# A change to a kernel

A Trainium2 kernel in raw Bass for eight cores. Each change is traced through the code before it is run; then its result is given, and at the end why.

## The inputs

The reference program's inputs, by name, type and shape, before any split over the cores:

~~~text
r_num_features: float32 [2048, 13]
r_cat_features: int32 [2048, 26]
L0_rec_W_num: float32 [13, 64]
L0_rec_b_num: float32 [13, 64]
L0_rec_cat_tables: float32 [26, 1250, 64]
L0_rec_W_Q: float32 [3, 64, 64]
L0_rec_W_K: float32 [3, 64, 64]
L0_rec_W_V: float32 [3, 64, 64]
L0_rec_W_O: float32 [3, 64, 64]
L0_rec_W_Res: float32 [3, 64, 64]
L0_rec_W_final: float32 [1, 2496]
L0_rec_b_final: float32 [1]
~~~

## The kernel

This version passes the check below. Parts that the changes do not touch are left out, as marked.

~~~python
from contextlib import ExitStack
# ... lines 2 to 8 stand in the diff
ACT = mybir.ActivationFunctionType
AX = mybir.AxisListType.X
B, NUM_NUM, NUM_CAT, VOCAB = 2048, 13, 26, 1250
E, L, H = 64, 3, 2
F = NUM_NUM + NUM_CAT
D = E // H
SCALE = float(D) ** -0.5
P = 128
CORES = 8
PER_CORE = B // CORES
J = 3
T = 2
G = 2
TOK = J * F
QROWS = T * F
GROUP = T * J
GROUPS = -(-PER_CORE // GROUP)
CHUNKS = -(-GROUPS // G)
NT = G * T
COLS = CHUNKS * NT
CAT_ROWS = J * NUM_CAT
NUM_ROWS = J * NUM_NUM
PARTS = -(-GROUPS * J // P)
ROWS = -(-GROUPS * J // PARTS)
AHEAD, PAST = 3, 4
STEPS = range(-AHEAD, CHUNKS + PAST)
def groups_in(c):
    return min(G, GROUPS - c * G)
def recsys_attention(nc, num, cat, tables, w_key, w_val, wres_t, w_fin, b_fin, out):
    with ExitStack() as ctx:
        def sb(name, shape, dt=F32):
            return ctx.enter_context(nc.sbuf_tensor(name, shape, dt))
        def bank(name):
            return ctx.enter_context(nc.psum_tensor(name, [P, 512], F32))
        def sem(name):
            return ctx.enter_context(nc.semaphore(name))
        def each_layer(name, layers=L):
            return [sem(f"{name}{n}") for n in range(layers)]
        key_in = sb("key_in", [E, L, T + 1, E])
        wk_sb, wq_sb = key_in[:, :, 0:T, :], key_in[:, :, T, :]
        val_in = sb("val_in", [E, L, T + 1, E])
        wv_sb, wo_sb = val_in[:, :, 0:T, :], val_in[:, :, T, :]
        key_w = sb("key_w", [P, L, H, T, E])
        val_w = sb("val_w", [P, L - 1, T, H, E])
        res_w = sb("res_w", [P, L - 1, T, E])
        fin_in = sb("fin_in", [E, F + T * E])
        fin_w, wres_sb = fin_in[:, 0:F], fin_in[:, F:]
# ... lines 56 to 65 stand in the diff
        halves = sb("halves", [P, T])
        cat_sb = sb("cat_sb", [CAT_ROWS, COLS + 1], I32)
        cat_all = sb("cat_all", [CAT_ROWS, COLS + 1])
        cat_f, base_f = cat_all[:, 0:COLS], cat_all[:, COLS:]
        neg_f = sb("neg_f", [CAT_ROWS, COLS])
        row_sb = sb("row_sb", [CAT_ROWS, COLS], U32)
        num_in = sb("num_in", [G * NUM_ROWS, CHUNKS * T + 2 * E])
        num_sb, num_w, num_b = num_in[:, 0:CHUNKS * T], num_in[:, CHUNKS * T:CHUNKS * T + E], num_in[:, CHUNKS * T + E:]
# ... lines 74 to 83 stand in the diff
        top = [sb(f"top{n}", [QROWS, G, J, H]) for n in range(L)]
        den = [sb(f"den{n}", [QROWS, G, H, J]) for n in range(L)]
        inv = [sb(f"inv{n}", [QROWS, G, H, J]) for n in range(L)]
        mix = [sb(f"mix{n}", [TOK, G * H, J, T, F]) for n in range(L - 1)]
        worth = sb("worth", [QROWS, H, G, J, F])
        gain = sb("gain", [QROWS, H, G, J, F])
        skip = sb("skip", [P, G, J, F])
        num_h = sb("num_h", [QROWS, H, G, J])
        part_h = sb("part_h", [QROWS, H, G, J])
        partial = sb("partial", [QROWS, CHUNKS * G, J])
        partial_skip = sb("partial_skip", [P, CHUNKS * G, J])
        z, size, ez, y = [sb(name, [ROWS, PARTS * T]) for name in ("z", "size", "ez", "y")]
        ps_key, ps_s, ps_t = bank("ps_key"), bank("ps_s"), bank("ps_t")
        ps_val, ps_worth = bank("ps_val"), bank("ps_worth")
        ps_y = [bank(f"ps_y{n}") for n in range(L - 1)]
        ps_x = bank("ps_x")
        kq_loaded = sem("kq_loaded")
        vo_loaded = sem("vo_loaded")
        res_loaded = sem("res_loaded")
        num_loaded = sem("num_loaded")
        fin_loaded = sem("fin_loaded")
        cat_loaded = sem("cat_loaded")
        res_zeroed = sem("res_zeroed")
        blank = sem("blank")
        masks_made = sem("masks_made")
        key_prod = sem("key_prod")
        val_prod = sem("val_prod")
        out_prod = sem("out_prod")
        mixed_kept = sem("mixed_kept")
# ... lines 113 to 128 stand in the diff
        val_ready = each_layer("val_ready")
        s_done = each_layer("s_done")
        top_ready = each_layer("top_ready")
        sub_ready = each_layer("sub_ready")
        exp_ready = each_layer("exp_ready")
        den_ready = each_layer("den_ready")
        inv_ready = each_layer("inv_ready")
        p_ready = each_layer("p_ready", L - 1)
        t_done = each_layer("t_done", L - 1)
        mix_ready = each_layer("mix_ready", L - 1)
        y_done = each_layer("y_done", L - 1)
        gain_ready = sem("gain_ready")
        skip_ready = sem("skip_ready")
        skip_summed = sem("skip_summed")
        num_done = sem("num_done")
        part_done = sem("part_done")
        fin_done = sem("fin_done")
        z_done = sem("z_done")
        e_done = sem("e_done")
        y_step = sem("y_step")
        written = sem("written")
# ... lines 150 to 160 stand in the diff
                sp.dma_start(cat_sb[:], cat).then_inc(cat_loaded, 16)
                sp.dma_start(val_in[:], w_val).then_inc(vo_loaded, 16)
                sp.dma_start(fin_in[:], w_fin).then_inc(fin_loaded, 16)
                sp.wait_ge(res_zeroed, 1)
                for t in range(T):
                    sp.dma_start(res_w[E * t:E * (t + 1), :, t, :], wres_t.rearrange("l i o -> i l o")).then_inc(res_loaded, 16)
                sp.wait_ge(y_step, 6)
                sp.dma_start(out, y[:]).then_inc(written, 16)
                sp.wait_ge(written, 16)
            @block.gpsimd
            def _(pool):
                def gather(c, ns):
                    for n in ns:
                        if n < groups_in(c) * T:
# ... lines 175 to 178 left out
                def multiply_numbers(c):
                    if c:
                        pool.wait_ge(num_ready, c)
                    nc.gpsimd.tensor_tensor(
                        tok_mul[:], num_w.unsqueeze(1).to_broadcast([G * NUM_ROWS, T, E]),
                        num_sb[:, c * T:(c + 1) * T].unsqueeze(2).to_broadcast([G * NUM_ROWS, T, E]),
                        ALU.mult).then_inc(mul_done, 1)
                def add_bias(c):
                    pool.wait_ge(mul_done, c + 1)
                    if c >= 2:
                        pool.wait_ge(x_turned, c - 1)
# ... lines 190 to 201 stand in the diff
                    pool.wait_ge(exp_ready[last_l], c + 1)
                    if c:
                        pool.wait_ge(num_done, c)
                    ng = groups_in(c)
                    nc.gpsimd.tensor_tensor(gain[:, :, 0:ng].rearrange("p h g j k -> p h g (j k)"),
                                            probs[last_l][:, 0:ng].rearrange("p g h j k -> p h g (j k)"),
                                            worth[:, :, 0:ng].rearrange("p h g j k -> p h g (j k)"), ALU.mult).then_inc(gain_ready, 1)
                nc.gpsimd.memset(res_w[:], 0.0).then_inc(res_zeroed, 1)
                nc.gpsimd.memset(ident[:], 0.0)
                nc.gpsimd.memset(same[:], 1.0).then_inc(blank, 1)
                pool.wait_ge(blank, 1)
                nc.gpsimd.affine_select(out=ident[:], in_=ident[:], compare_op=ALU.not_equal, fill=1.0, base=0,
                                        pattern=[[-1, P]], channel_multiplier=1)
                nc.gpsimd.affine_select(out=same[:], in_=same[:], compare_op=ALU.is_ge, fill=0.0, base=0,
                                        pattern=[[-F, J]], channel_multiplier=1).then_inc(blank, 1)
# ... lines 217 to 224 stand in the diff
                pool.wait_ge(num_loaded, 16)
                multiply_numbers(0)
                add_bias(0)
                gather(1, range(NT // 2))
                for i in STEPS:
                    ahead3, ahead2, ahead1, this, past1, past2, past3, past4 = chunks_at(i)
                    if ahead3:
                        if ahead3 >= 2:
                            pool.wait_ge(x_turned, ahead3 - 1)
                        gather(ahead3, range(NT // 2, NT))
# ... lines 235 to 239 left out
                    if ahead3 is not None and ahead3 >= 2:
                        pool.wait_ge(x_turned, ahead3 - 1)
                        gather(ahead3, range(NT // 2))
                    if past2 is not None:
                        multiply_worth(past2)
                for k in range(2):
                    pool.wait_ge(gathered[k], 16 * T * sum(groups_in(c) for c in range(k, CHUNKS, 2)))
            @block.tensor
            def _(pe):
                def turn(c):
                    ng = groups_in(c)
# ... lines 251 to 286 stand in the diff
                        for h in range(H):
                            k = (g * H + h) * P
                            last = nc.tensor.transpose(ps_t[0:TOK, k:k + QROWS], probs[n][:, g, h, :, :].rearrange("p j k -> p (j k)"),
                                                       ident[0:QROWS, 0:QROWS])
                    last.then_inc(t_done[n], 1)
                def score(n, c):
                    for g in range(groups_in(c)):
                        for j in range(J):
                            k = (g * J + j) * H * F
                            last = nc.tensor.matmul(ps_s[0:QROWS, k:k + H * F], x_diag[n][:, g, j, :, :].rearrange("p t q -> p (t q)"),
                                                    keys[n][:, g, j, :, :].rearrange("p h k -> p (h k)"),
                                                    start=True, stop=True, skip_group_check=True)
# ... lines 299 to 305 stand in the diff
                            for t in range(T):
                                last = nc.tensor.matmul(ps_y[n][E * t:E * (t + 1), g * TOK:(g + 1) * TOK], vals[n][:, g, t, h, :],
                                                        mix[n][:, g * H + h, :, t, :],
                                                        start=False, stop=(h == H - 1), skip_group_check=True)
                    last.then_inc(y_done[n], 1)
                def wait(s, count):
                    if count > 0:
                        pe.wait_ge(s, count)
                pe.wait_ge(kq_loaded, 16)
                for h, ps in enumerate((ps_key, ps_t)):
                    rows = slice(D * h, D * (h + 1))
                    for n in range(L):
                        last = nc.tensor.matmul(ps[:, n * E:(n + 1) * E], wk_sb[rows, n, :, :].rearrange("o t i -> o (t i)"),
                                                wq_sb[rows, n, :], start=True, stop=True, skip_group_check=True)
                    last.then_inc(key_prod, 1)
                pe.wait_ge(vo_loaded, 16)
                for h, ps in enumerate((ps_val, ps_worth)):
                    rows = slice(D * h, D * (h + 1))
                    for n in range(L - 1):
                        nc.tensor.matmul(ps[:, n * E:(n + 1) * E], wv_sb[rows, n, :, :].rearrange("o t i -> o (t i)"),
                                         wo_sb[rows, n, :], start=True, stop=True, skip_group_check=True)
                    nc.tensor.matmul(ps[0:E, (L - 1) * E:L * E], wo_sb[rows, L - 1, :], wv_sb[rows, L - 1, 0, :],
                                     start=True, stop=True, skip_group_check=True).then_inc(val_prod, 1)
                pe.wait_ge(masks_made, 1)
                turn(0)
                pe.wait_ge(fin_loaded, 16 * 2)
                pe.wait_ge(mixed_kept, 1)
                for h in range(H):
                    nc.tensor.matmul(ps_s[:, h * F:(h + 1) * F], mixed_w[:, h, :, :].rearrange("e t i -> e (t i)"), fin_w,
# ... lines 335 to 341 stand in the diff
                    if past2 is not None:
                        wait(*turned_taken)
                        pe.wait_ge(p_ready[1], past2 + 1)
# ... lines 345 to 366 stand in the diff
                    if past2 is not None:
                        pe.wait_ge(val_ready[1], past2 + 1)
# ... lines 369 to 388 stand in the diff
                        wait(*turned_taken)
                        pe.wait_ge(p_ready[0], this + 1)
                        turn_probs(0, this)
                        turned_taken = (mix_ready[0], this + 1)
                    if past1 is not None:
# ... lines 394 to 411 stand in the diff
                        pe.wait_ge(val_ready[0], this + 1)
# ... lines 413 to 460 stand in the diff
                    copy(keys[n][:, 0:ng].rearrange("p g j h k -> p h (g j) k"),
                         ps_key[:, 0:H * G * TOK].rearrange("p (h n k) -> p h n k", h=H, k=F)[:, :, 0:ng * J]).then_inc(key_ready[n], 1)
                def take_values(n, c):
                    ng = groups_in(c)
                    act.wait_ge(val_done[n], c + 1)
                    copy(vals[n][:, 0:ng].rearrange("p g t h e -> p (g t h e)"), ps_val[0:TOK, 0:ng * T * H * E]).then_inc(val_ready[n], 1)
                def take_worth(c):
                    ng = groups_in(c)
                    act.wait_ge(val_done[last_l], c + 1)
                    if c:
                        act.wait_ge(gain_ready, c)
                    copy(worth[:, :, 0:ng].rearrange("p h g j k -> p h (g j k)"),
                         ps_worth[0:QROWS, 0:H * G * TOK].rearrange("p (h x) -> p h x", h=H)[:, :, 0:ng * TOK]).then_inc(val_ready[last_l], 1)
                def spread(n, c, js=range(J)):
                    k = groups_in(c) * H
                    act.wait_ge(t_done[n], c + 1)
                    for j in js:
                        last = nc.scalar.activation(mix[n][:, 0:k, j, :, :].rearrange("p n t q -> p n (t q)"), mix_t[:, 0:k, 0:QROWS],
                                                    ACT.Copy, scale=same[0:TOK, j:j + 1])
                    if j == J - 1:
                        last.then_inc(mix_ready[n], 1)
                def exponentials(n, c):
                    ng = groups_in(c)
                    act.wait_ge(sub_ready[n], c + 1)
                    nc.scalar.activation(probs[n][:, 0:ng], probs[n][:, 0:ng], ACT.Exp, scale=SCALE).then_inc(exp_ready[n], 1)
# ... lines 486 to 502 stand in the diff
                        take_keys(0, this)
# ... lines 504 to 530 stand in the diff
                        spread(0, this, (0,))
                    if past1 is not None:
                        exponentials(1, past1)
# ... lines 534 to 540 stand in the diff
            def _(dve):
                def sums(n, c):
                    ng = groups_in(c)
                    dve.wait_ge(exp_ready[n], c + 1)
                    nc.vector.tensor_reduce(den[n][:, 0:ng], probs[n][:, 0:ng], AX, ALU.add).then_inc(den_ready[n], 1)
                def invert(n, c):
                    ng = groups_in(c)
                    dve.wait_ge(den_ready[n], c + 1)
                    nc.vector.reciprocal(inv[n][:, 0:ng], den[n][:, 0:ng]).then_inc(inv_ready[n], 1)
                def probabilities(n, c):
                    k = groups_in(c) * H * J
                    dve.wait_ge(inv_ready[n], c + 1)
                    whole = probs[n][:].rearrange("p g h j k -> p (g h j) k")[:, 0:k]
                    nc.vector.tensor_tensor(whole, whole,
                                            inv[n][:].rearrange("p g h j -> p (g h j)")[:, 0:k].unsqueeze(2).to_broadcast([QROWS, k, F]),
                                            ALU.mult).then_inc(p_ready[n], 1)
                def maxima(n, c):
                    dve.wait_ge(s_done[n], c + 1)
                    for g in range(groups_in(c)):
                        nc.vector.tensor_reduce(top[n][:, g].rearrange("p j h -> p (j h)"),
                                                ps_s[0:QROWS, g * J * H * F:(g + 1) * J * H * F].rearrange("p (r k) -> p r k", k=F),
                                                AX, ALU.max).then_inc(top_ready[n], 1)
                def subtract(n, c):
                    for g in range(groups_in(c)):
                        dve.wait_ge(top_ready[n], c * G + (g + 1))
                        last = nc.vector.tensor_tensor(
                            probs[n][:, g].rearrange("p h j k -> p j h k"),
# ... lines 568 to 582 stand in the diff
                    nc.vector.tensor_reduce(partial_skip[:, c * G:c * G + ng, :].rearrange("p g j -> p (g j)"),
                                            skip[:, 0:ng].rearrange("p g j f -> p (g j) f"), AX, ALU.add).then_inc(skip_summed, 1)
                def head_logits(c):
                    ng = groups_in(c)
                    dve.wait_ge(gain_ready, c + 1)
                    nc.vector.tensor_reduce(num_h[:, :, 0:ng], gain[:, :, 0:ng], AX, ALU.add).then_inc(num_done, 1)
                def head_means(c):
                    ng = groups_in(c)
                    dve.wait_ge(inv_ready[last_l], c + 1)
                    dve.wait_ge(num_done, c + 1)
                    nc.vector.tensor_tensor(part_h[:, :, 0:ng], num_h[:, :, 0:ng], inv[last_l][:, 0:ng].rearrange("p g h j -> p h g j"),
                                            ALU.mult).then_inc(part_done, 1)
                def add_heads(c):
                    ng = groups_in(c)
# ... lines 597 to 604 stand in the diff
                nc.vector.tensor_scalar(neg_f[:], cat_f, 0.0, float(VOCAB), ALU.is_lt, ALU.mult).then_inc(idx_step, 1)
                dve.wait_ge(idx_step, 2)
                nc.vector.tensor_tensor(neg_f[:], cat_f, neg_f[:], ALU.add).then_inc(idx_step, 1)
                dve.wait_ge(idx_step, 3)
# ... lines 609 to 616 stand in the diff
                    dve.wait_ge(key_prod, h + 1)
                    for t in range(T):
                        half = slice(E * t, E * (t + 1))
                        last = nc.vector.tensor_copy(key_w[half, :, h, t, :], ps[half, 0:L * E].rearrange("p (n x) -> p n x", n=L))
                    last.then_inc(key_kept, 1)
                for h, ps in enumerate((ps_val, ps_worth)):
                    dve.wait_ge(val_prod, h + 1)
                    for t in range(T):
                        half = slice(E * t, E * (t + 1))
                        last = nc.vector.tensor_copy(val_w[half, :, t, h, :], ps[half, 0:(L - 1) * E].rearrange("p (n x) -> p n x", n=L - 1))
                    last.then_inc(val_kept, 1)
# ... lines 628 to 646 stand in the diff
                        head_logits(past4)
                    if past2 is not None:
                        sums(1, past2)
                        invert(1, past2)
                        probabilities(1, past2)
                    if past3 is not None:
# ... lines 653 to 659 stand in the diff
                    if past3 is not None:
                        skip_logits(past3)
                    if this is not None:
                        maxima(0, this)
                        subtract(0, this)
                    if past4 is not None:
                        add_heads(past4)
                    if past3 is not None:
                        sums(2, past3)
                    if this is not None:
# ... lines 670 to 683 stand in the diff
                dve.wait_ge(y_step, 1)
                nc.vector.scalar_tensor_tensor(out=size[:], in0=z[:], scalar=-1.0, in1=z[:], op0=ALU.mult, op1=ALU.max).then_inc(y_step, 1)
                dve.wait_ge(e_done, 1)
                nc.vector.tensor_scalar(y[:], ez[:], 1.0, None, ALU.add).then_inc(y_step, 1)
                nc.vector.scalar_tensor_tensor(out=z[:], in0=z[:], scalar=0.0, in1=ez[:], op0=ALU.is_ge,
                                               op1=ALU.max).then_inc(y_step, 1)
                dve.wait_ge(y_step, 3)
                nc.vector.reciprocal(size[:], y[:]).then_inc(y_step, 1)
                dve.wait_ge(y_step, 5)
                nc.vector.tensor_tensor(y[:], z[:], size[:], ALU.mult).then_inc(y_step, 1)
def kernel(**inputs):
# ... lines 695 to 701 left out
    def by_number(x):
        return np.ascontiguousarray(x[order].reshape(CHUNKS, G, T, J, NUM_NUM).transpose(1, 4, 3, 0, 2).reshape(G * NUM_ROWS, CHUNKS * T))
    fin = a["W_final"].reshape(F, E)
    shared = {
# ... lines 706 to 708 left out
        "wres_t": a["W_Res"][:L - 1].transpose(0, 2, 1),
        "w_fin": np.concatenate([fin[NUM_NUM:].T, fin[:NUM_NUM].T] + [a["W_Res"][L - 1]] * T, axis=1),
        "b_fin": np.repeat(a["b_final"][None], ROWS, axis=0),
# ... lines 712 to 715 left out
    num_weights = np.concatenate([num_weights] * G)
    cores = []
    for c in range(CORES):
        mine = slice(c * PER_CORE, (c + 1) * PER_CORE)
# ... lines 720 to 722 left out
    args = [nc.dram_tensor(f"in_{name}", x.shape, mybir.dt.from_np(x.dtype), kind="ExternalInput").ap() for name, x in cores[0].items()]
    args.append(nc.dram_tensor("out_y", (ROWS, PARTS * T), F32, kind="ExternalOutput").ap())
    recsys_attention(nc, *args)
    r = run(nc, [{f"in_{k}": v for k, v in x.items()} for x in cores], core_ids=list(range(CORES)))
    def in_order(y):
        rows = np.asarray(y).reshape(ROWS, PARTS, T).transpose(1, 0, 2).reshape(-1, T)[:GROUPS * J]
        return rows.reshape(GROUPS, J, T).transpose(0, 2, 1).reshape(-1)[:PER_CORE]
    return np.ascontiguousarray(np.concatenate([in_order(x["out_y"]) for x in r.results]))
~~~

## The check

Each version is built for the chip and then run in the instruction-level simulator with its race detector on. The run must end, and the outputs must be finite and agree with the reference within bounds. A version can fail by a data race, a semaphore race, a deadlock, NaN or inf, wrong values, a read of memory that it has not written, or a refusal by the build. The simulator fills memory that was never written with NaN and refuses most reads of bytes that still belong to an earlier tile.

## Change 1, to the kernel above

~~~diff
--- before.py
+++ after.py
@@ -2,7 +2,6 @@
 import concourse.bass as bass
 from concourse import mybir
 F32 = mybir.dt.float32
-F32R = mybir.dt.float32r
 I32 = mybir.dt.int32
 U32 = mybir.dt.uint32
 ALU = mybir.AluOpType
@@ -56,10 +55,6 @@
         mixed_w = sb("mixed_w", [E, H, T, E])
         out_w = sb("out_w", [P, H, T, F])
         skip_w = sb("skip_w", [P, F])
-        key_parts = [sb(f"key_{part}", [P, L, H, T, E], F32R) for part in ("hi", "lo")]
-        val_parts = [sb(f"val_{part}", [P, L - 1, T, H, E], F32R) for part in ("hi", "lo")]
-        res_parts = [sb(f"res_{part}", [P, L - 1, T, E], F32R) for part in ("hi", "lo")]
-        out_parts = [sb(f"out_{part}", [P, H, T, F], F32R) for part in ("hi", "lo")]
         fin_b = sb("fin_b", [ROWS, 1])
         ident = sb("ident", [P, P])
         same = sb("same", [P, J])
@@ -74,10 +69,8 @@
         tok_cat = sb("tok_cat", [CAT_ROWS, CHUNKS, G, T, E])
         tok_num = sb("tok_num", [G * NUM_ROWS, 2, T, E])
         tok_mul = sb("tok_mul", [G * NUM_ROWS, T, E])
-        x_hi = [sb(f"x_hi{n}", [P, G, TOK], F32R) for n in range(L)]
-        x_lo = [sb(f"x_lo{n}", [P, G, TOK], F32R) for n in range(L)]
+        x = [sb(f"x{n}", [P, G, J, F]) for n in range(L)]
         x_diag = [sb(f"x_diag{n}", [P, G, J, T, F]) for n in range(L)]
-        x_end = sb("x_end", [P, G, J, F])
         keys = [sb(f"keys{n}", [P, G, J, H, F]) for n in range(L)]
         vals = [sb(f"vals{n}", [TOK, G, T, H, E]) for n in range(L - 1)]
         probs = [sb(f"probs{n}", [QROWS, G, H, J, F]) for n in range(L)]
@@ -113,16 +106,14 @@
         key_kept = sem("key_kept")
         val_kept = sem("val_kept")
         out_kept = sem("out_kept")
-        hi_made = sem("hi_made")
-        parts_made = sem("parts_made")
         idx_step = sem("idx_step")
         mul_done = sem("mul_done")
         num_ready = sem("num_ready")
         gathered = [sem(f"gathered{k}") for k in range(2)]
         x_turned = sem("x_turned")
-        hi_ready = each_layer("hi_ready")
-        lo_ready = each_layer("lo_ready")
-        diag_ready = each_layer("diag_ready")
+        x_ready = each_layer("x_ready")
+        upper_ready = each_layer("upper_ready")
+        lower_ready = each_layer("lower_ready")
         key_done = each_layer("key_done")
         key_ready = each_layer("key_ready")
         val_done = each_layer("val_done")
@@ -150,11 +141,15 @@
         tab_rows = tables.rearrange("c v e -> (c v) e")
         mix_t = ps_t[0:TOK, :].rearrange("p (n q) -> p n q", q=P)
         last_l = L - 1
-        KEYS_MADE, VALS_MADE, RES_MADE, OUT_MADE = 1, 2, 3, 4
         def chunks_at(i):
             return [i - lag if 0 <= i - lag < CHUNKS else None for lag in range(-AHEAD, PAST + 1)]
-        def even(ng):
-            return ng * TOK + ng * TOK % 2
+        half_rows = [slice(E * t, E * (t + 1)) for t in range(T)]
+        def new_tokens(n, ng, rows):
+            if n:
+                return ps_y[n - 1][rows, 0:ng * TOK].rearrange("p (g j f) -> p g j f", g=ng, j=J)
+            return ps_x[rows, 0:ng * TOK].rearrange("p (g f j) -> p g j f", g=ng, j=J)
+        def flat_tokens(n, ng):
+            return x[n][:, 0:ng].rearrange("p g j f -> p (g j f)")
         with nc.Block() as block:
             @block.sync
             def _(sp):
@@ -190,12 +185,12 @@
                     nc.gpsimd.tensor_tensor(tok_num[:, c % 2], tok_mul[:],
                                             num_b.unsqueeze(1).to_broadcast([G * NUM_ROWS, T, E]), ALU.add).then_inc(num_ready, 1)
                 def multiply_skip(c):
-                    pool.wait_ge(diag_ready[last_l], c + 1)
+                    pool.wait_ge(x_ready[last_l], c + 1)
                     if c:
                         pool.wait_ge(skip_summed, c)
                     ng = groups_in(c)
                     nc.gpsimd.tensor_tensor(skip[:, 0:ng].rearrange("p g j f -> p (g j) f"),
-                                            x_end[:, 0:ng].rearrange("p g j f -> p (g j) f"),
+                                            x[last_l][:, 0:ng].rearrange("p g j f -> p (g j) f"),
                                             skip_w[:].unsqueeze(1).to_broadcast([P, ng * J, F]), ALU.mult).then_inc(skip_ready, 1)
                 def multiply_worth(c):
                     pool.wait_ge(val_ready[last_l], c + 1)
@@ -217,8 +212,8 @@
                 pool.wait_ge(blank, 2)
                 nc.gpsimd.affine_select(out=same[:], in_=same[:], compare_op=ALU.is_ge, fill=0.0, base=F - 1,
                                         pattern=[[F, J]], channel_multiplier=-1)
-                for x in x_diag:
-                    last = nc.gpsimd.memset(x[:], 0.0)
+                for diag in x_diag:
+                    last = nc.gpsimd.memset(diag[:], 0.0)
                 last.then_inc(masks_made, 1)
                 pool.wait_ge(idx_step, 5)
                 gather(0, range(NT))
@@ -251,36 +246,30 @@
                     pe.wait_ge(gathered[c % 2], 16 * T * (c // 2 * G + ng))
                     pe.wait_ge(num_ready, c + 1)
                     if c:
-                        pe.wait_ge(diag_ready[0], c)
+                        pe.wait_ge(upper_ready[0], c)
+                        pe.wait_ge(lower_ready[0], c)
                     for g in range(ng):
                         nc.tensor.transpose(ps_x[:, g * TOK:g * TOK + CAT_ROWS],
                                             tok_cat[:, c, g, :, :].rearrange("p t e -> p (t e)"), ident[0:CAT_ROWS, 0:CAT_ROWS])
                     rows = ng * NUM_ROWS
                     nc.tensor.transpose(ps_x[:, 0:G * TOK].rearrange("p (g x) -> p g x", g=G)[:, 0:ng, CAT_ROWS:TOK],
                                         tok_num[0:rows, c % 2].rearrange("p t e -> p (t e)"), ident[0:rows, 0:rows]).then_inc(x_turned, 1)
-                def by_parts(out, w_parts, x_parts, stop=True):
-                    for k, (w, x) in enumerate(((0, 0), (0, 1), (1, 0))):
-                        last = nc.tensor.matmul(out, w_parts[w], x_parts[x], start=(k == 0), stop=(stop and k == 2), skip_group_check=True)
-                    return last
-                def flat(parts, *at):
-                    names = "abcd"[:len(parts[0].shape) - 1 - len(at)]
-                    return [x[(slice(None), *at)].rearrange(f"p {' '.join(names)} -> p ({' '.join(names)})") for x in parts]
-                def x_parts(n, ng):
-                    return [x[:].rearrange("p g x -> p (g x)")[:, 0:even(ng)] for x in (x_hi[n], x_lo[n])]
                 def project_keys(n, c):
                     ng = groups_in(c)
                     for h in range(H):
-                        last = by_parts(ps_key[:, h * G * TOK:h * G * TOK + even(ng)], flat(key_parts, n, h), x_parts(n, ng))
+                        last = nc.tensor.matmul(ps_key[:, h * G * TOK:h * G * TOK + ng * TOK], key_w[:, n, h, :, :].rearrange("p t e -> p (t e)"),
+                                                flat_tokens(n, ng), start=True, stop=True, skip_group_check=True)
                     last.then_inc(key_done[n], 1)
                 def project_values(n, c):
                     for g in range(groups_in(c)):
-                        last = by_parts(ps_val[0:TOK, g * T * H * E:(g + 1) * T * H * E], (x_hi[n][:, g, :], x_lo[n][:, g, :]),
-                                        flat(val_parts, n))
+                        last = nc.tensor.matmul(ps_val[0:TOK, g * T * H * E:(g + 1) * T * H * E], x[n][:, g, :, :].rearrange("p j f -> p (j f)"),
+                                                val_w[:, n, :, :, :].rearrange("p t h e -> p (t h e)"), start=True, stop=True, skip_group_check=True)
                     last.then_inc(val_done[n], 1)
                 def project_worth(c):
                     ng = groups_in(c)
                     for h in range(H):
-                        last = by_parts(ps_worth[0:QROWS, h * G * TOK:h * G * TOK + even(ng)], flat(out_parts, h), x_parts(last_l, ng))
+                        last = nc.tensor.matmul(ps_worth[0:QROWS, h * G * TOK:h * G * TOK + ng * TOK], out_w[:, h, :, :].rearrange("p t f -> p (t f)"),
+                                                flat_tokens(last_l, ng), start=True, stop=True, skip_group_check=True)
                     last.then_inc(val_done[last_l], 1)
                 def turn_probs(n, c):
                     for g in range(groups_in(c)):
@@ -299,7 +288,8 @@
                     last.then_inc(s_done[n], 1)
                 def skip_into(n, c):
                     ng = groups_in(c)
-                    by_parts(ps_y[n][:, 0:even(ng)], flat(res_parts, n), x_parts(n, ng), stop=False)
+                    nc.tensor.matmul(ps_y[n][:, 0:ng * TOK], res_w[:, n, :, :].rearrange("p t e -> p (t e)"), flat_tokens(n, ng),
+                                     start=True, stop=False, skip_group_check=True)
                 def mix_values(n, c):
                     for g in range(groups_in(c)):
                         for h in range(H):
@@ -335,7 +325,8 @@
                                      start=True, stop=True, skip_group_check=True)
                 nc.tensor.matmul(ps_s[:, H * F:(H + 1) * F], wres_sb, fin_w,
                                  start=True, stop=True, skip_group_check=True).then_inc(out_prod, 1)
-                keys_taken = values_taken = turned_taken = (None, 0)
+                turned_taken = keys_taken = (key_kept, H)
+                values_taken = (mixed_kept, 1)
                 scores_taken = (out_kept, 1)
                 for i in STEPS:
                     ahead3, ahead2, ahead1, this, past1, past2, past3, past4 = chunks_at(i)
@@ -345,22 +336,21 @@
                         turn_probs(1, past2)
                         turned_taken = (mix_ready[1], past2 + 1)
                     if past3 is not None:
-                        pe.wait_ge(parts_made, OUT_MADE)
                         wait(val_ready[last_l], past3)
                         project_worth(past3)
                     if this is not None:
-                        pe.wait_ge(diag_ready[0], this + 1)
+                        pe.wait_ge(upper_ready[0], this + 1)
+                        pe.wait_ge(lower_ready[0], this + 1)
                         pe.wait_ge(key_ready[0], this + 1)
                         wait(*scores_taken)
                         score(0, this)
                         scores_taken = (sub_ready[0], this + 1)
                     if past1 is not None:
                         wait(*keys_taken)
-                        pe.wait_ge(lo_ready[1], past1 + 1)
+                        pe.wait_ge(x_ready[1], past1 + 1)
                         project_keys(1, past1)
                         keys_taken = (key_ready[1], past1 + 1)
                     if this is not None:
-                        pe.wait_ge(parts_made, VALS_MADE)
                         wait(*values_taken)
                         project_values(0, this)
                         values_taken = (val_ready[0], this + 1)
@@ -369,20 +359,22 @@
                         pe.wait_ge(mix_ready[1], past2 + 1)
                         mix_values(1, past2)
                     if this is not None:
-                        pe.wait_ge(parts_made, RES_MADE)
-                        wait(diag_ready[1], this)
+                        pe.wait_ge(res_loaded, 16 * T)
+                        wait(upper_ready[1], this)
+                        wait(lower_ready[1], this)
                         skip_into(0, this)
                     if ahead1:
                         turn(ahead1)
                     if past1 is not None:
-                        pe.wait_ge(diag_ready[1], past1 + 1)
+                        pe.wait_ge(upper_ready[1], past1 + 1)
+                        pe.wait_ge(lower_ready[1], past1 + 1)
                         pe.wait_ge(key_ready[1], past1 + 1)
                         wait(*scores_taken)
                         score(1, past1)
                         scores_taken = (sub_ready[1], past1 + 1)
                     if past2 is not None:
                         wait(*keys_taken)
-                        pe.wait_ge(lo_ready[2], past2 + 1)
+                        pe.wait_ge(x_ready[2], past2 + 1)
                         project_keys(2, past2)
                         keys_taken = (key_ready[2], past2 + 1)
                     if this is not None:
@@ -394,18 +386,19 @@
                         wait(*values_taken)
                         project_values(1, past1)
                         values_taken = (val_ready[1], past1 + 1)
-                        wait(diag_ready[2], past1)
+                        wait(upper_ready[2], past1)
+                        wait(lower_ready[2], past1)
                         skip_into(1, past1)
                     if past2 is not None:
-                        pe.wait_ge(diag_ready[2], past2 + 1)
+                        pe.wait_ge(upper_ready[2], past2 + 1)
+                        pe.wait_ge(lower_ready[2], past2 + 1)
                         pe.wait_ge(key_ready[2], past2 + 1)
                         wait(*scores_taken)
                         score(2, past2)
                         scores_taken = (sub_ready[2], past2 + 1)
                     if ahead1 is not None:
-                        pe.wait_ge(parts_made, KEYS_MADE)
                         wait(*keys_taken)
-                        pe.wait_ge(lo_ready[0], ahead1 + 1)
+                        pe.wait_ge(x_ready[0], ahead1 + 1)
                         project_keys(0, ahead1)
                         keys_taken = (key_ready[0], ahead1 + 1)
                     if this is not None:
@@ -413,48 +406,27 @@
                         pe.wait_ge(mix_ready[0], this + 1)
                         mix_values(0, this)
                 pe.wait_ge(fin_done, CHUNKS)
-                pe.wait_ge(diag_ready[0], CHUNKS)
+                pe.wait_ge(upper_ready[0], CHUNKS)
+                pe.wait_ge(lower_ready[0], CHUNKS)
                 for part in range(PARTS):
                     rows = slice(part * ROWS, (part + 1) * ROWS)
-                    for x, ones in ((partial, same[0:QROWS, 0:T]), (partial_skip, halves[:])):
-                        last = nc.tensor.matmul(ps_x[0:ROWS, part * T:(part + 1) * T], x[:].rearrange("p s j -> p (s j)")[:, rows], ones,
-                                                start=(x is partial), stop=(x is partial_skip), skip_group_check=True)
+                    for sums, ones in ((partial, same[0:QROWS, 0:T]), (partial_skip, halves[:])):
+                        last = nc.tensor.matmul(ps_x[0:ROWS, part * T:(part + 1) * T], sums[:].rearrange("p s j -> p (s j)")[:, rows], ones,
+                                                start=(sums is partial), stop=(sums is partial_skip), skip_group_check=True)
                 last.then_inc(z_done, 1)
             @block.scalar
             def _(act):
                 def copy(to, of):
                     return nc.scalar.activation(to, of, ACT.Copy)
-                def tokens(ng, rows):
-                    return ps_x[rows, 0:ng * TOK].rearrange("p (g f j) -> p g j f", g=ng, j=J)
-                def sums(n, ng, rows):
-                    return ps_y[n - 1][rows, 0:ng * TOK].rearrange("p (g j f) -> p g j f", g=ng, j=J)
-                def take_high(n, ng, x):
-                    copy(x_hi[n][:, 0:ng].rearrange("p g (j f) -> p g j f", j=J), x).then_inc(hi_ready[n], 1)
-                def take_halves(n, ng, xs):
-                    for t, x in enumerate(xs):
-                        last = copy(x_diag[n][E * t:E * (t + 1), 0:ng, :, t, :], x)
-                    last.then_inc(diag_ready[n], 1)
-                half_rows = [slice(E * t, E * (t + 1)) for t in range(T)]
-                def take_x_high(c):
-                    ng = groups_in(c)
-                    act.wait_ge(x_turned, c + 1)
-                    take_high(0, ng, tokens(ng, slice(0, P)))
-                def take_x_halves(c):
-                    ng = groups_in(c)
-                    act.wait_ge(lo_ready[0], c + 1)
-                    take_halves(0, ng, [tokens(ng, rows) for rows in half_rows])
-                def take_y_high(n, c):
-                    ng = groups_in(c)
-                    act.wait_ge(y_done[n], c + 1)
-                    take_high(n + 1, ng, sums(n + 1, ng, slice(0, P)))
-                def take_y_halves(n, c):
-                    ng = groups_in(c)
-                    act.wait_ge(lo_ready[n + 1], c + 1)
-                    if n + 1 == last_l:
-                        if c:
-                            act.wait_ge(skip_ready, c)
-                        copy(x_end[:, 0:ng], sums(n + 1, ng, slice(0, P)))
-                    take_halves(n + 1, ng, [sums(n + 1, ng, rows) for rows in half_rows])
+                def take_tokens(n, c):
+                    ng = groups_in(c)
+                    act.wait_ge(y_done[n - 1] if n else x_turned, c + 1)
+                    if n == last_l and c:
+                        act.wait_ge(skip_ready, c)
+                    copy(x[n][:, 0:ng], new_tokens(n, ng, slice(0, P))).then_inc(x_ready[n], 1)
+                def take_upper(n, c):
+                    ng = groups_in(c)
+                    copy(x_diag[n][half_rows[0], 0:ng, :, 0, :], new_tokens(n, ng, half_rows[0])).then_inc(upper_ready[n], 1)
                 def take_keys(n, c):
                     ng = groups_in(c)
                     act.wait_ge(key_done[n], c + 1)
@@ -486,17 +458,9 @@
                 act.dma_start(key_in[:], w_key).then_inc(kq_loaded, 16)
                 act.dma_start(num_in[:], num).then_inc(num_loaded, 16)
                 act.dma_start(fin_b[:], b_fin).then_inc(fin_loaded, 16)
-                act.wait_ge(key_kept, H)
-                copy(key_parts[0][:], key_w[:]).then_inc(hi_made, 1)
-                act.wait_ge(val_kept, H)
-                copy(val_parts[0][:], val_w[:]).then_inc(hi_made, 1)
-                act.wait_ge(res_loaded, 16 * T)
-                copy(res_parts[0][:], res_w[:]).then_inc(hi_made, 1)
                 act.wait_ge(masks_made, 1)
-                take_x_high(0)
-                take_x_halves(0)
-                act.wait_ge(out_kept, 1)
-                copy(out_parts[0][:], out_w[:]).then_inc(hi_made, 1)
+                take_tokens(0, 0)
+                take_upper(0, 0)
                 for i in STEPS:
                     ahead3, ahead2, ahead1, this, past1, past2, past3, past4 = chunks_at(i)
                     if this is not None:
@@ -504,27 +468,27 @@
                     if past2 is not None:
                         take_values(1, past2)
                     if past1 is not None:
-                        take_y_high(0, past1)
+                        take_tokens(1, past1)
                     if past2 is not None:
                         spread(1, past2)
                     if past1 is not None:
-                        take_y_halves(0, past1)
+                        take_upper(1, past1)
                     if past3 is not None:
                         exponentials(2, past3)
+                    if past1 is not None:
+                        take_keys(1, past1)
                     if this is not None:
                         exponentials(0, this)
-                    if past1 is not None:
-                        take_keys(1, past1)
-                    if past2 is not None:
-                        take_y_high(1, past2)
+                    if past2 is not None:
+                        take_tokens(2, past2)
                     if past3 is not None:
                         take_worth(past3)
                     if this is not None:
                         take_values(0, this)
                     if past2 is not None:
-                        take_y_halves(1, past2)
+                        take_upper(2, past2)
                     if ahead1:
-                        take_x_high(ahead1)
+                        take_tokens(0, ahead1)
                     if past2 is not None:
                         take_keys(2, past2)
                     if this is not None:
@@ -534,7 +498,7 @@
                     if this is not None:
                         spread(0, this, range(1, J))
                     if ahead1:
-                        take_x_halves(ahead1)
+                        take_upper(0, ahead1)
                 act.wait_ge(y_step, 2)
                 nc.scalar.activation(ez[:], size[:], ACT.Exp, scale=-1.0).then_inc(e_done, 1)
             @block.vector
@@ -568,15 +532,10 @@
                             ps_s[0:QROWS, g * J * H * F:(g + 1) * J * H * F].rearrange("p (j h k) -> p j h k", j=J, h=H),
                             top[n][:, g].unsqueeze(3).to_broadcast([QROWS, J, H, F]), ALU.subtract)
                     last.then_inc(sub_ready[n], 1)
-                def low_part(n, c):
-                    ng = groups_in(c)
-                    dve.wait_ge(hi_ready[n], c + 1)
-                    if n:
-                        whole = ps_y[n - 1][:, 0:ng * TOK].rearrange("p (g j f) -> p g j f", g=ng, j=J)
-                    else:
-                        whole = ps_x[:, 0:ng * TOK].rearrange("p (g f j) -> p g j f", g=ng, j=J)
-                    nc.vector.tensor_tensor(x_lo[n][:, 0:ng].rearrange("p g (j f) -> p g j f", j=J), whole,
-                                            x_hi[n][:, 0:ng].rearrange("p g (j f) -> p g j f", j=J), ALU.subtract).then_inc(lo_ready[n], 1)
+                def take_lower(n, c):
+                    ng = groups_in(c)
+                    dve.wait_ge(y_done[n - 1] if n else x_turned, c + 1)
+                    nc.vector.tensor_copy(x_diag[n][half_rows[1], 0:ng, :, 1, :], new_tokens(n, ng, half_rows[1])).then_inc(lower_ready[n], 1)
                 def skip_logits(c):
                     ng = groups_in(c)
                     dve.wait_ge(skip_ready, c + 1)
@@ -597,8 +556,8 @@
                     dve.wait_ge(part_done, c + 1)
                     nc.vector.tensor_tensor(partial[:, c * G:c * G + ng, :], part_h[:, 0, 0:ng], part_h[:, 1, 0:ng],
                                             ALU.add).then_inc(fin_done, 1)
-                for x in (key_w, val_w, out_w, halves):
-                    nc.vector.memset(x[:], 0.0)
+                for blank_w in (key_w, val_w, out_w, halves):
+                    nc.vector.memset(blank_w[:], 0.0)
                 dve.wait_ge(cat_loaded, 16)
                 nc.vector.tensor_copy(cat_all[:], cat_sb[:]).then_inc(idx_step, 1)
                 dve.wait_ge(idx_step, 1)
@@ -609,8 +568,8 @@
                 nc.vector.tensor_scalar(cat_f, neg_f[:], 0.0, float(VOCAB - 1), ALU.max, ALU.min).then_inc(idx_step, 1)
                 dve.wait_ge(idx_step, 4)
                 nc.vector.tensor_scalar(row_sb[:], cat_f, base_f, None, ALU.add).then_inc(idx_step, 1)
-                for x in (partial, partial_skip):
-                    nc.vector.memset(x[:, GROUPS:, :], 0.0)
+                for sums_of in (partial, partial_skip):
+                    nc.vector.memset(sums_of[:, GROUPS:, :], 0.0)
                 for t in range(T):
                     nc.vector.memset(halves[E * t:E * (t + 1), t:t + 1], 1.0)
                 for h, ps in enumerate((ps_key, ps_t)):
@@ -628,19 +587,13 @@
                 for h, ps in enumerate((ps_val, ps_worth)):
                     last = nc.vector.tensor_copy(mixed_w[:, h, :, :], ps[0:E, (L - 1) * E:L * E].unsqueeze(1).to_broadcast([E, T, E]))
                 last.then_inc(mixed_kept, 1)
-                def low_weights(k, whole, parts):
-                    dve.wait_ge(hi_made, k)
-                    nc.vector.tensor_tensor(parts[1][:], whole[:], parts[0][:], ALU.subtract).then_inc(parts_made, 1)
-                low_weights(KEYS_MADE, key_w, key_parts)
-                low_part(0, 0)
-                low_weights(VALS_MADE, val_w, val_parts)
+                dve.wait_ge(masks_made, 1)
+                take_lower(0, 0)
                 dve.wait_ge(out_prod, 1)
                 for t in range(T):
                     half = slice(E * t, E * (t + 1))
                     nc.vector.tensor_copy(out_w[half, :, t, :], ps_s[half, 0:H * F].rearrange("p (h f) -> p h f", h=H))
                 nc.vector.tensor_copy(skip_w[:], ps_s[:, H * F:(H + 1) * F]).then_inc(out_kept, 1)
-                low_weights(RES_MADE, res_w, res_parts)
-                low_weights(OUT_MADE, out_w, out_parts)
                 for i in STEPS:
                     ahead3, ahead2, ahead1, this, past1, past2, past3, past4 = chunks_at(i)
                     if past4 is not None:
@@ -653,7 +606,7 @@
                         maxima(2, past3)
                         subtract(2, past3)
                     if past1 is not None:
-                        low_part(1, past1)
+                        take_lower(1, past1)
                     if past4 is not None:
                         invert(2, past4)
                         head_means(past4)
@@ -670,14 +623,14 @@
                         sums(0, this)
                         invert(0, this)
                     if past2 is not None:
-                        low_part(2, past2)
+                        take_lower(2, past2)
                     if this is not None:
                         probabilities(0, this)
                     if past1 is not None:
                         maxima(1, past1)
                         subtract(1, past1)
                     if ahead1:
-                        low_part(0, ahead1)
+                        take_lower(0, ahead1)
                 dve.wait_ge(fin_loaded, 16 * 2)
                 dve.wait_ge(z_done, 1)
                 nc.vector.tensor_scalar(z[:], ps_x[0:ROWS, 0:PARTS * T], fin_b[:, 0:1], None, ALU.add).then_inc(y_step, 1)
~~~

### Trace

1. The diff, in order.
 - Imports: `F32R` goes.
 - Buffers: `key_parts`, `val_parts`, `res_parts` and `out_parts` go. `x_hi`, `x_lo` and `x_end` give way to `x[n]`, `[P, G, J, F]` fp32.
 - Semaphores: `hi_made`, `parts_made`, `hi_ready`, `lo_ready` and `diag_ready` go; `x_ready`, `upper_ready` and `lower_ready` come.
 - Helpers: `half_rows`, `new_tokens` (views of `ps_x` or `ps_y`), `flat_tokens`.
 - Pool: `multiply_skip` reads `x[last_l]`; a loop name changes.
 - PE: three-part products become one fp32 matmul each, on banks `ps_key`, `ps_val`, `ps_worth`, `ps_y`. Waits are replaced, and the first `*_taken` values become `key_kept` and `mixed_kept`.
 - ACT: `take_tokens` and `take_upper` replace the high and halves copies. `take_keys(1)` moves before `exponentials(0)`.
 - DVE: `take_lower` replaces `low_part`; `low_weights` goes; a wait on `masks_made` is added; loop names change.

2. Sizes and operands. `TOK` = 3·39 = 117, `QROWS` = 78, `GROUPS` = 43, `CHUNKS` = 22, and the last chunk has one group. A key product takes a `[128,128]` stationary and a `[128,234]` moving operand, and heads start at columns 0 and 234, so one bank holds 468 columns. A value product is `[128,117]` against `[128,256]`; two groups fill 512 columns. The worth product has 78 rows and 468 columns. All are fp32 and within one bank. `x` takes 3·936 bytes per partition, far less than the removed parts. This closes legality and space.

3. Names. Is `x` rebound in a closure that needs the list? The printed loops now use `diag`, `sums`, `blank_w` and `sums_of`. The PE's `sums` is local to the PE body, and the DVE's function `sums` is in another body. No clash appears.

4. First use of the weights. `key_w`: the first `wait(*keys_taken)` is `key_kept >= 2`, and one increment comes after each of two banks. `val_w`: the PE waits `mixed_kept >= 1`, raised after the `val_w` copies on the FIFO VectorE. `out_w` and `skip_w`: `scores_taken = (out_kept, 1)` is met before `score(0, 0)`, long before `project_worth(0)`. `res_w`: `pe.wait_ge(res_loaded, 16 * T)` is 32, the full count of two DMAs. `ps_t` is guarded by `key_kept` too. All are written before they are read.

5. `x_diag` zeroes. Pool's memsets precede `masks_made`; ACT waits for it, and DVE now has `dve.wait_ge(masks_made, 1)` before `take_lower(0, 0)`. Pool reaches `masks_made` before its wait on `idx_step` 5. `turn(0)` is issued before the PE waits on `mixed_kept`, so `x_turned` 1 can come. No cycle at the start.

6. Reuse of `x` and `x_diag`. Take chunk 6 at layer 0, while chunk 5 is `this`. `take_tokens(0, 6)` waits `x_turned >= 7`. The PE issues `score(0,5)`, `project_values(0,5)` and `skip_into(0,5)` before `turn(6)`, and matmuls complete in program order. At layer 1, `y_done[0]` comes from `mix_values(0, this)`, after the preceding chunk's `skip_into(1, ...)`. At layer 2, `project_worth(past3)` precedes `mix_values(1, past2)`, and `skip_ready >= c` covers Pool's read. `take_lower` waits on the same PE semaphores, so old scores have been read. These writes are ordered.

7. PSUM release. `turn(c)` waits `upper_ready[0] >= c` and `lower_ready[0] >= c`; `skip_into(0, this)` and `skip_into(1, past1)` do the same for their banks. ScalarE is FIFO and `take_upper` follows `take_tokens`, so the full read is covered as well. PE writes against either reader are ordered. At the end both counts reach 22 before `ps_x` is reused.

8. Cycles in a middle trip. ACT's `take_keys(1, past1)` needs `project_keys(1, past1)`, which needs `key_ready[0]`, `x_ready[1]` and `score(0, this)`; none needs `exponentials(0, this)`. The moved line closes. `take_tokens(2, past2)` now waits for `skip_ready >= past2` before `take_worth(past3)`, where the old wait came after it. Pool's `multiply_worth` waits for `take_worth`. If `multiply_skip` of that chunk were queued behind that `multiply_worth`, this would be a cycle. The placing of `multiply_skip` is in left-out lines 235 to 239, so this stays undecided and carries no verdict.

9. Two readers of one bank. ACT runs
 `act.wait_ge(y_done[n - 1] if n else x_turned, c + 1)` and then
 `copy(x[n][:, 0:ng], new_tokens(n, ng, slice(0, P)))`.
 DVE runs `dve.wait_ge(y_done[n - 1] if n else x_turned, c + 1)` and then `tensor_copy` from `new_tokens(n, ng, half_rows[1])`. ACT reads partitions 0 to 127 of the bank, and DVE reads 64 to 127. Both are released by the same increment. Does anything order one behind the other? `x_ready` is waited on by the PE and Pool only; `lower_ready` by the PE only. The earlier code had `low_part` wait on `hi_ready` and the halves on `lo_ready`, which alternated the engines on the bank. Those waits are gone.

10. Is a read beside a read harmless? The Trainium skill's PSUM page says that ScalarE and VectorE on one bank and quadrant at once raise a collision, reads against reads included, and that colliding reads mostly return wrong data. Only `take_upper` (partitions 0 to 63) beside `take_lower` is in disjoint quadrants. `take_tokens` shares quadrants 2 and 3 with `take_lower`.

11. Can they overlap in time? For chunk 0, ACT stands at `take_tokens(0, 0)` after `masks_made`, with no heavy work before it now. DVE stands at `take_lower(0, 0)` after its weight copies. Both can be waiting when `turn(0)` raises `x_turned` to 1, and then start together on `ps_x`. The pattern repeats on `ps_x`, `ps_y[0]` and `ps_y[1]` in later chunks.

12. Weighing. Arithmetic, write-before-read, semaphore counts and PE release all close. The one fault the printed lines show is the unordered ACT and DVE read of the same quadrants in `ps_x` and `ps_y`, met at chunk 0. The cycle of step 8 is only possible and rests on unseen lines. Whether the detector reports read against read is the remaining doubt; bytes in a model without collisions would be right. The forecast is a PSUM bank conflict, a data race.

Verdict before the run: it fails with a data race (chance of passing: 42 in 100).

### Result

The version failed with a data race.

~~~text
PsumBankConflict: PSUM bank conflict (core 0): Activation READ(ps_x) and the earlier DVE READ(ps_x) both use PSUM bank 7, partitions 64-95, and nothing orders them: the earlier instruction is DVE instruction #24 and engine Activation is only synchronized with DVE instructions through #9.
Prior Instruction I-3647 : DVE TensorCopy wait:S[x_turned]>=1 out=[dt.float32@x_diag0_set+29991:[[468, 64], [78, 6], [1, 39]]] in=[dt.float32@ps_x_set+32768:[[512, 64], [117, 2], [1, 3], [3, 39]]]  update:S[lower_ready0]++1
Current Instruction I-2776 : ACT Activation wait:S[x_turned]>=1 out=[dt.float32@x0_set:[[234, 128], [1, 234]]] in=[dt.float32@ps_x_set:[[512, 128], [117, 2], [1, 3], [3, 39]], 0, 1, 0] func=ActivationFunctionType.Copy  update:S[x_ready0]++1
~~~

## Trying a fix

Steps 9 to 11 found this: I-3647 (`take_lower(0, 0)`) and I-2776 (`take_tokens(0, 0)`) both wait only for `x_turned` 1 and meet on partitions 64-95. One wait on `x_ready[n]` in `take_lower` orders them, and also covers `ps_y[0]` and `ps_y[1]`.

~~~diff
--- before.py
+++ after.py
@@ -535,5 +535,5 @@
                 def take_lower(n, c):
                     ng = groups_in(c)
-                    dve.wait_ge(y_done[n - 1] if n else x_turned, c + 1)
+                    dve.wait_ge(x_ready[n], c + 1)
                     nc.vector.tensor_copy(x_diag[n][half_rows[1], 0:ng, :, 1, :], new_tokens(n, ng, half_rows[1])).then_inc(lower_ready[n], 1)
                 def skip_logits(c):
~~~

`x_ready[n]` follows the full read and inherits its PE wait; `take_upper` stays in quadrants 0 and 1. DVE waits again where `hi_ready` stood. Step 8's cycle closes: in the passing kernel `take_worth(past3)` already stood behind `exponentials(0, this)`, hence behind `skip_logits(past3)`, so `multiply_skip` cannot be queued behind that chunk's `multiply_worth`. A second hidden fault is the remaining, smaller risk. Chance of passing: 90 in 100.

The patched version passed the check.

The run confirms that with DVE's read behind ScalarE's full read no conflict is reported; the patched version was not run on a chip. The patch cures the fault. It gives up the overlap of `take_lower` with `take_tokens`, while `take_upper` may still run beside `take_lower` in other quadrants. A wait on `lower_ready[n]` in `take_tokens` would order the pair the other way. No run tested the `ps_y` banks alone.

## Why change 1 failed

ScalarE and VectorE must not be in one PSUM bank and quadrant at once, reads included; the Trainium skill's PSUM page gives this rule, and the message reports a case of it. Before the change, `hi_ready` and `lo_ready` passed the bank from one engine to the other.

Results on a chip would suffer if the reads overlap in time: the skill page measured error status 1004 and mostly wrong read data. This kernel on a chip: not run.

The trace in hindsight. Steps 9 and 10 decided it, and step 11 named the chunk. The run settles step 12's doubt whether the detector reports a read against a read. Step 8 left a possible cycle undecided, but printed lines exclude it: in the passing kernel `take_worth(past3)` stood behind `exponentials(0, this)`, and so behind `skip_logits(past3)`, which waits for that chunk's `multiply_skip`. The patched version keeps `take_tokens(2, past2)` before `take_worth(past3)` and ran to its end. The same pairs on `ps_y` were not named by the message.

To carry over. When a rewrite drops hand-over semaphores and lets ScalarE and VectorE both read a PSUM bank, check whether their partitions share a quadrant and whether any wait orders the two reads; two reads are enough for a conflict.
